# A change to a kernel

A Trainium2 kernel in raw Bass. Each change is traced through the code before it is run; then its result is given, and at the end why.

## The inputs

The reference program's inputs, by name, type and shape:

~~~text
x: float32 [8, 128, 128]
ctx_1024: float32 [8, 120, 128]
L0_attn_Wqkv: float32 [384, 128]
L0_attn_Wg: float32 [16, 128]
L0_attn_bg: float32 [16]
L0_attn_Wb: float32 [16, 128]
L0_attn_bb: float32 [16]
L0_attn_Wout: float32 [128, 128]
L0_xattn_Wq: float32 [128, 128]
L0_xattn_bq: float32 [128]
L0_xattn_Wk: float32 [128, 128]
L0_xattn_bk: float32 [128]
L0_xattn_Wv: float32 [128, 128]
L0_xattn_bv: float32 [128]
L0_xattn_Wo: float32 [128, 128]
L0_xattn_bo: float32 [128]
L0_ffn_W1: float32 [128, 512]
L0_ffn_b1: float32 [512]
L0_ffn_quantum_phases: float32 [512]
L0_ffn_quantum_weights_real: float32 [512]
L0_ffn_quantum_weights_imag: float32 [512]
L0_ffn_W2: float32 [512, 128]
L0_ffn_b2: float32 [128]
L1_attn_W_in: float32 [128, 512]
L1_attn_b_in: float32 [512]
L1_attn_W_x: float32 [256, 32]
L1_attn_b_x: float32 [32]
L1_attn_W_dt: float32 [256, 256]
L1_attn_b_dt: float32 [256]
L1_attn_W_out: float32 [256, 128]
L1_attn_b_out: float32 [128]
L1_attn_A_log: float32 [256, 16]
L1_attn_D_param: float32 [256]
L1_xattn_gamma_media: float32 [128]
L1_xattn_beta_media: float32 [128]
L1_xattn_gamma_lat: float32 [128]
L1_xattn_beta_lat: float32 [128]
L1_xattn_Wq: float32 [128, 1024]
L1_xattn_bq: float32 [1024]
L1_xattn_Wkv: float32 [128, 2048]
L1_xattn_bkv: float32 [2048]
L1_xattn_Wo: float32 [1024, 128]
L1_xattn_bo: float32 [128]
L1_ffn_W_r: float32 [128, 128]
L1_ffn_W_k: float32 [128, 128]
L1_ffn_W_v: float32 [128, 128]
L1_ffn_mu_r: float32 [128]
L1_ffn_mu_k: float32 [128]
~~~

## The kernel

This version passes the check below. Parts that the changes do not touch are left out, as marked.

~~~python
from contextlib import ExitStack
import numpy as np
import concourse.bass as bass
from concourse import mybir
F32 = mybir.dt.float32
BF16 = mybir.dt.bfloat16
ALU = mybir.AluOpType
ACT = mybir.ActivationFunctionType
AX = mybir.AxisListType
P = 128
B, T, D = 8, 128, 128
BT = B * T
HB = B // 2
BANK = 512
H, DH = 16, 8
C = 8
NC = T // C
TC = 120
NM = TC // 16
NK = NM * 16
FF = 512
NF = FF // P
DI = 256
NH = DI // P
NS = 16
XH = 8
KV = TC + T
EPS = 1e-5
TWO_PI = float(2 * np.pi)
PI_F = float(np.nextafter(np.float32(np.pi), np.float32(0)))
ROUND = 1.5 * 2.0 ** 23
PACKS = {
    "first": [("w_qkvgb", 3 * D + 2 * H), ("gate_bias", 2), ("xT", BT), ("ident", P)],
    "early": [("w_out0", D), ("wq0", D), ("wk0", D), ("wv0", D), ("wo0", D), ("bq0", 1), ("bk0", 1),
              ("bv0", 1), ("mask_k", NK), ("mask_v", D), ("ctxT", B * TC)],
    "fold": [("wq1T", XH * D), ("wk1T", XH * D), ("wv1T", XH * D), ("wo1", XH * D), ("bq1", XH), ("bv1", XH)],
    "late": [("w1", FF), ("b1", NF), ("theta", NF), ("w_re", NF), ("w_im", NF), ("w2", NF * D), ("w_in", 2 * DI),
             ("b_in", 2 * NH), ("w_x", NH * 2 * NS), ("w_dt", NH * DI), ("b_dt", NH), ("w_out", NH * D),
             ("a_log", NH * NS), ("d_skip", NH), ("b_x", 1), ("g_lat", 1), ("be_lat", 1),
             ("w_r", D), ("w_k", D), ("w_v", D), ("mu_r", 1), ("mu_k", 1),
# ... lines 41 to 46 stand in the diff
        out[name] = (at, n)
        at += n
    return out, at
def decoder(nc, first, x, early, context, fold, late, rows, out):
# ... lines 51 to 59 stand in the diff
        for pack in PACKS:
            cols, n = columns(pack)
            tiles[pack] = sb(f"{pack}_in", [P, n])
            for name, (at, w) in cols.items():
                where[name] = (pack, at, w)
        def W(name):
            pack, at, w = where[name]
            return tiles[pack][:, at:at + w]
        row_in = sb("rows_in", [P, len(ROWS), D])
        pick = sb("pick_wide", [3 * 2 * NS, 2 * NS, P], BF16)
        ident = W("ident")
        xrow = sb("xrow", [P, 2, B, D])
        xres = sb("xres", [P, B, D])
        xcol = sb("xcol", [P, B, T])
        key0 = sb("key0", [P, B, NK])
        val0 = sb("val0", [P, B, D])
        kvT = sb("kvT", [P, B, KV])
        kv_ctx = sb("kv_ctx", [P, B, D])
        kv_lat = sb("kv_lat", [P, B, D])
        fold_qk = sb("fold_qk", [P, XH, D])
        fold_vo = sb("fold_vo", [P, XH, D])
        fold_bq = sb("fold_bq", [P, XH])
        fold_bo = sb("fold_bo", [P, D])
        stats = sb("stats", [P, B, 6])
        mv = sb("mv", [P, B, 2])
        veps = sb("veps", [P, B])
        rstd = sb("rstd", [P, B])
# ... lines 87 to 94 left out
        ps = ctx.enter_context(nc.psum_tensor("ps", [P, 8 * BANK], F32))
# ... lines 96 to 108 left out
        def bank(k, n=1):
            return ps[:, k * BANK:(k + n) * BANK]
# ... lines 111 to 114 left out
        square = A(2 * T * DH)
        end = A.at
        A.at = 0
        sub_t = A(NC * 2 * DH * C)
# ... lines 119 to 123 left out
        Kend = A(T * DH).rearrange("p (c t j) -> p c t j", t=C, j=DH)
        NP = 2
        sub_p = A(NP * 2 * DH * C)
        assert A.at <= end
        A.at = end
        norm2 = A(2 * T)
        inv = A(2 * T)
        K = A(T * DH).rearrange("p (t j) -> p t j", j=DH)
        Q = A(T * DH).rearrange("p (t j) -> p t j", j=DH)
        gates = A(2 * T)
        decay = A(T * C).rearrange("p (c t i) -> p c t i", t=C, i=C)
        bdecay = A(T * C).rearrange("p (c t i) -> p c t i", t=C, i=C)
        gcum = A(T).rearrange("p (c t) -> p c t", t=C)
        bgcum = A(T).rearrange("p (c t) -> p c t", t=C)
        low = A(T * C).rearrange("p (c t i) -> p c t i", t=C, i=C)
        att = A(T * C).rearrange("p (c t i) -> p c t i", t=C, i=C)
        X = A(T * 2 * DH).rearrange("p (c t n) -> p c t n", t=C, n=2 * DH)
        U = A(T * DH).rearrange("p (c t i) -> p c t i", t=C, i=DH)
        state = A(NC * DH * DH).rearrange("p (c i j) -> p c i j", i=DH, j=DH)
        Qg = A(T * DH).rearrange("p (c t j) -> p c t j", t=C, j=DH)
        NR = NC // 2
        gram = A.at
        prod_o = A(2 * NR * DH * C * DH)
        gram_k = arena[:, gram:gram + NC * DH * C * (C - 1) // 2]
        gram_q = arena[:, gram + NC * DH * C * (C - 1) // 2:gram + NC * DH * C * C]
        osb, ot = K.rearrange("p t j -> p (t j)"), Q.rearrange("p t j -> p (t j)")
# ... lines 150 to 155 stand in the diff
        s2_q = A(BT)
        s2_max, s2_den, s2_rden = A(B * H), A(B * H), A(B * H)
        s2_e, s2_p = A(B * NK), A(B * NK)
        s2_pT, s2_oT = A(BT), A(BT)
        s3_ang = A(NF * BT).rearrange("p (n t) -> p n t", n=NF)
        s3_banks = (0, 2, 6, 4)
        s3_t = A(2 * BT).rearrange("p (n t) -> p n t", n=2)
        s3_act = A(NF * BT).rearrange("p (n t) -> p n t", n=NF)
        s3_th, s3_n, s3_sin, s3_cf, s3_bias = (sb(f"s3_{name}", [P, n * NF])[:] for name, n in
                                               (("th", 2), ("n", 2), ("sin", 2), ("cf", 1), ("bias", 1)))
        A = Arena()
        u4 = A(NH * BT).rearrange("p (n t) -> p n t", n=NH)
        gz = A(NH * BT).rearrange("p (n t) -> p n t", n=NH)
        dt = A(NH * BT).rearrange("p (n t) -> p n t", n=NH)
        dtu = A(NH * BT).rearrange("p (n t) -> p n t", n=NH)
        neg_a = A(NH * NS).rearrange("p (n s) -> p n s", n=NH)
        bc_f = A(BT)
        bc_r = A(BT)
        bc_mid = A(BT // 2).bitcast(BF16)
        bc_parts = A(BT // 2).bitcast(BF16)
        diag_d = A(NH * P).rearrange("p (n c) -> p n c", n=NH)
        fade = A(3 * BT).rearrange("p (n t) -> p n t", n=3)
        drive = A(3 * BT).rearrange("p (n t) -> p n t", n=3)
        hist = A(2 * BT).rearrange("p (n t) -> p n t", n=2)
        seen = A(2 * BT).rearrange("p (n t) -> p n t", n=2)
        c_wide = A(2 * BT).rearrange("p (n t) -> p n t", n=2)
# ... lines 182 to 197 left out
        def within_chunk(tt, c):
            return tt(prod_a[:, :, c % NR].rearrange("p j t i -> p t i j"), att[:, c].unsqueeze(2).to_broadcast([P, C, DH, C]),
                      U[:, c].rearrange("p j i -> p i j").unsqueeze(1).to_broadcast([P, C, DH, C]), ALU.mult)
        def substitute(tt, then, room, first_chunk, end, i):
            n, left, cs = end - first_chunk, C - 1 - i, slice(first_chunk, end)
            terms = room[:, 0:n * left * 2 * DH].rearrange("p (c t n) -> p c t n", c=n, t=left)
            then(tt(terms, low[:, cs, i + 1:, i:i + 1].to_broadcast([P, n, left, 2 * DH]),
                    X[:, cs, i:i + 1, :].to_broadcast([P, n, left, 2 * DH]), ALU.mult))
            return tt(X[:, cs, i + 1:, :], X[:, cs, i + 1:, :], terms, ALU.subtract)
        block = ctx.enter_context(nc.Block())
        @block.sync
        def _(sp):
# ... lines 210 to 213 left out
            sp.dma_start(tiles["early"][:], early).then_inc(S("early_in"), 16)
            sp.dma_start(kv_ctx[0:TC], context).then_inc(S("ctx_in"), 16)
# ... lines 216 to 223 left out
        def _(ve):
            count = [0]
            def step(ins):
                count[0] += 1
                ins.then_inc(S("vector_step"), 1)
            def join():
                ve.wait_ge(S("vector_step"), count[0])
            def then(ins):
                step(ins)
# ... lines 233 to 257 left out
            def statistics(batches, src):
                for b in batches:
                    step(nc.vector.bn_stats(stats[:, b], src[:, b]))
                join()
                for b in batches:
                    step(nc.vector.bn_aggr(mv[:, b], stats[:, b]))
                join()
            def norm_finish(n, part, batches, src, dst):
                ve.wait_ge(S("rstd"), halves(n, part))
                for b in batches:
                    ts(dst[:, b], src[:, b], mv[:, b, 0:1], rstd[:, b:b + 1],
                       ALU.subtract, ALU.mult).then_inc(S("normed"), 1)
                ve.wait_ge(S("normed"), normed(n, batches[-1] + 1))
            for b in range(1, B, 2):
                ve.wait_ge(S("qkv_mm"), b + 1)
                nc.vector.tensor_copy(qkvt[:, :, b], bank(b)[:, 0:3 * D + 2 * H].rearrange("p (n h) -> p n h", h=H)).then_inc(S("qkv_odd"), 1)
            for n in range(2):
                h = slice(n * T, (n + 1) * T)
                ve.wait_ge(S("square"), n + 1)
                nc.vector.tensor_reduce(norm2[:, h], square[:, n * T * DH:(n + 1) * T * DH].rearrange("p (t j) -> p t j", j=DH),
                                        AX.X, ALU.add).then_inc(S("square_sum"), 1)
                ve.wait_ge(S("square_sum"), n + 1)
                ts(norm2[:, h], norm2[:, h], 1e-24, None, ALU.max).then_inc(S("floored"), 1)
            for n, dst in ((0, K), (1, Q)):
                h = slice(n * T, (n + 1) * T)
                ve.wait_ge(S("norm_root"), n + 1)
                then(nc.vector.reciprocal(inv[:, h], norm2[:, h]))
                tt(dst, bank(2 * n, 2).rearrange("p (j t) -> p t j", j=DH),
                   inv[:, h].unsqueeze(2).to_broadcast([P, T, DH]), ALU.mult).then_inc(S("unit"), 1)
            ve.wait_ge(S("gates"), 2)
            ve.wait_ge(S("v_turned"), 1)
# ... lines 289 to 301 stand in the diff
                step(nc.vector.tensor_reduce(low[:, :, t, 0:t], rows_k[t - 1], AX.X, ALU.add))
            ve.wait_ge(S("decayed"), 4)
            join()
            tt(low, low, bdecay, ALU.mult).then_inc(S("low_ready"), 1)
            ve.wait_ge(S("low_ready"), 1)
            ve.wait_ge(S("w_start"), 1)
            ve.wait_ge(S("beta_v"), 1)
            for i in range(C - 1):
                ins = substitute(tt, then, sub_t, 0, NC - NP, i)
                if i < C - 2:
                    then(ins)
# ... lines 313 to 319 stand in the diff
                need[g] = count[0]
            def half_join(g):
                ve.wait_ge(S("vector_step"), need[g])
            rows_i = [slice(0, DH // 2), slice(DH // 2, DH)]
# ... lines 324 to 355 stand in the diff
            step(within_chunk(tt, c))
            ve.wait_ge(S("prods"), 2 * c + 1)
            step(nc.vector.tensor_reduce(parts[:, 0], prod_s[:, :, c % NR].rearrange("p j t i -> p t i j"), AX.X, ALU.add))
            join()
            then(nc.vector.tensor_reduce(parts[:, 1], prod_a[:, :, c % NR].rearrange("p j t i -> p t i j"), AX.X, ALU.add))
            tt(osb.rearrange("p (i t) -> p t i", i=DH)[:, c * C:], parts[:, 0], parts[:, 1], ALU.add).then_inc(S("osb_last"), 1)
            for n in range(2):
                ve.wait_ge(S("key0_mm"), n + 1)
                stt(key0[:, n * HB:(n + 1) * HB],
                    bank(n)[:, 0:HB * TC].rearrange("p (b t) -> p b t", b=HB)[:, :, 0:NK], W("bk0"),
                    W("mask_k").unsqueeze(1).to_broadcast([P, HB, NK]), ALU.add, ALU.mult).then_inc(S("key0"), 1)
            ve.wait_ge(S("o_rows_mm"), 2 * 4)
            nc.vector.tensor_copy(ot.rearrange("p (n i) -> p i n", i=DH)[:, 4:],
                                  bank(7).rearrange("p (i n) -> p i n", i=4)).then_inc(S("o_rows_second"), 1)
            for n in range(2):
                ve.wait_ge(S("val0_mm"), n + 1)
                tt(val0[0:NK, n * HB:(n + 1) * HB], bank(2 + n)[0:NK].rearrange("p (b c) -> p b c", b=HB),
                   W("mask_v")[0:NK].unsqueeze(1).to_broadcast([NK, HB, D]), ALU.mult).then_inc(S("val0"), 1)
            ve.wait_ge(S("o_cols_mm"), 2 * HB)
            nc.vector.tensor_copy(otT[:, 512:], bank(5)).then_inc(S("o_cols_second"), 1)
            norms(stage_norms(1, 6))
            ve.wait_ge(S("ctx_in"), 16)
            cr = kv_ctx
            for b in range(B):
                step(nc.vector.bn_stats(cstats[0:TC, b], cr[0:TC, b]))
            join()
            for b in range(B):
                step(nc.vector.bn_aggr(cmv[0:TC, b], cstats[0:TC, b]))
            join()
            ts(cveps[0:TC], cmv[0:TC, :, 1], EPS, None, ALU.add).then_inc(S("ctx_var"), 1)
            def by_head(ap, g):
                return ap[:, g * HB:(g + 1) * HB].unsqueeze(2).to_broadcast([P, HB, NM, H])
            s2m, s2d, s2r = (ap.rearrange("p (b h) -> p b h", h=H) for ap in (s2_max, s2_den, s2_rden))
            s2e, s2p = (ap.rearrange("p (b m h) -> p b m h", b=B, h=H) for ap in (s2_e, s2_p))
            for g in range(2):
                h = slice(g * HB, (g + 1) * HB)
                ve.wait_ge(S("score0"), (g + 1) * HB)
                sc = bank(2 + g).rearrange("p (b n) -> p b n", b=HB)[:, :, 0:NK]
                then(nc.vector.tensor_reduce(s2m[:, h], sc.rearrange("p b (m h) -> p b h m", h=H), AX.X, ALU.max))
                tt(s2e[:, h], sc.rearrange("p b (m h) -> p b m h", h=H), by_head(s2m, g),
                   ALU.subtract).then_inc(S("score0_shift"), 1)
            for g in range(2):
                h = slice(g * HB, (g + 1) * HB)
                ve.wait_ge(S("exp0"), g + 1)
                then(nc.vector.tensor_reduce(s2d[:, h], s2e[:, h].rearrange("p b m h -> p b h m"), AX.X, ALU.add))
# ... lines 401 to 403 left out
            for b in range(B):
                ts(kv_ctx[0:TC, b], cr[0:TC, b], cmv[0:TC, b, 0:1], crstd[0:TC, b:b + 1],
# ... lines 406 to 435 left out
            for g in range(2):
# ... lines 437 to 441 left out
                step(nc.vector.tensor_copy(bc_parts[32:64, h], bc_mid[0:32, h]))
                then(tt(bc_r[0:32, h], bc_r[0:32, h], bc_mid[0:32, h], ALU.subtract))
                nc.vector.tensor_copy(bc_parts[64:96, h], bc_r[0:32, h]).then_inc(S("bc_parts"), 1)
            for n in range(NH):
# ... lines 446 to 448 left out
                if n == 0:
# ... lines 450 to 452 left out
                    step(tt(dt[:, 0], dt[:, 0], dtu[:, 0], ALU.add))
# ... lines 454 to 456 left out
            for n in range(NH):
                if n:
                    ve.wait_ge(S("exp_lost"), 1)
                    ve.wait_ge(S("dt_relu"), 2)
                    step(tt(dt[:, 1], dt[:, 1], dtu[:, 1], ALU.add))
# ... lines 462 to 505 left out
            def shift(k):
# ... lines 507 to 509 left out
                then(nc.vector.tensor_reduce(mx, sim, AX.X, ALU.max))
# ... lines 511 to 525 left out
            def mix(part):
# ... lines 527 to 529 left out
                for n in range(2):
                    step(ts(mixed[:, n, h], xpad[:, h, 0:T], omm[:, n:n + 1], None, ALU.mult))
# ... lines 532 to 543 left out
            for k in range(2 * B):
# ... lines 545 to 547 left out
                tt(pr, pr, s5_rden[:, k % 2].unsqueeze(2).to_broadcast([P, 4, KV]), ALU.mult).then_inc(S("prob5"), 1)
# ... lines 549 to 578 left out
        def _(po):
            count = [0]
            def step(ins):
                count[0] += 1
                ins.then_inc(S("pool_step"), 1)
            def join():
                po.wait_ge(S("pool_step"), count[0])
            def then(ins):
                step(ins)
# ... lines 588 to 594 left out
            step(nc.gpsimd.memset(decay.rearrange("p c t i -> p c (t i)")[:, :, 0::C + 1], 1.0))
# ... lines 596 to 598 left out
            po.wait_ge(S("gates"), 2)
            for t in range(1, C):
                ins = tt(decay[:, :, t, 0:t], decay[:, :, t - 1, 0:t],
                         alpha[:, :, t:t + 1].to_broadcast([P, NC, t]), ALU.mult)
# ... lines 603 to 606 left out
            tt(gcum, decay[:, :, :, 0], alpha[:, :, 0:1].to_broadcast([P, NC, C]), ALU.mult).then_inc(S("decayed"), 1)
# ... lines 608 to 610 left out
            tt(bdecay, decay, beta.unsqueeze(3).to_broadcast([P, NC, C, C]), ALU.mult).then_inc(S("decayed"), 1)
            po.wait_ge(S("decayed"), 4)
            po.wait_ge(S("unit"), 1)
            tt(X[:, :, :, DH:], K.rearrange("p (c t) j -> p c t j", t=C),
               bgcum.unsqueeze(3).to_broadcast([P, NC, C, DH]), ALU.mult).then_inc(S("w_start"), 1)
            po.wait_ge(S("unit"), 2)
            Kc = K.rearrange("p (c t) j -> p c t j", t=C)
            Qc = Q.rearrange("p (c t) j -> p c t j", t=C)
            at = 0
            for t in range(C):
                n = NC * (t + 1) * DH
                tt(gram_q[:, at:at + n].rearrange("p (c i j) -> p c i j", i=t + 1, j=DH),
                   Qc[:, :, t:t + 1, :].to_broadcast([P, NC, t + 1, DH]), Kc[:, :, 0:t + 1, :],
                   ALU.mult).then_inc(S("gram_q"), 1)
                at += n
            po.wait_ge(S("square_sum"), 2)
            po.wait_ge(S("v_turned"), 1)
            tt(Kend, Kc, decay[:, :, C - 1, :].unsqueeze(3).to_broadcast([P, NC, C, DH]), ALU.mult).then_inc(S("k_end"), 1)
            step(tt(Qg, Qc, gcum.unsqueeze(3).to_broadcast([P, NC, C, DH]), ALU.mult))
            po.wait_ge(S("low_ready"), 1)
            po.wait_ge(S("w_start"), 1)
            po.wait_ge(S("beta_v"), 1)
            for i in range(C - 1):
                ins = substitute(tt, then, sub_p, NC - NP, NC, i)
                if i < C - 2:
                    then(ins)
            ins.then_inc(S("solved_last"), 1)
            po.wait_ge(S("att_raw"), C)
            tt(att, att, decay, ALU.mult).then_inc(S("att_ready"), 1)
            po.wait_ge(S("att_ready"), 1)
            join()
            po.wait_ge(S("unit"), 2)
            po.wait_ge(S("solved"), 1)
            for c in range(NC):
                if c:
                    po.wait_ge(S("state_ready"), 2 * c)
                if c >= NR:
                    po.wait_ge(S("o_mm"), c - NR + 1)
# ... lines 649 to 655 stand in the diff
                po.wait_ge(S("var"), halves(n, g))
                tt(rstd[:, h], veps[:, h], mhalf[:, h], ALU.pow).then_inc(S("rstd"), 1)
            def residual(n, g, bias):
                h = slice(g * HB, (g + 1) * HB)
                po.wait_ge(S("normed"), normed(n - 1, (g + 1) * HB))
                tt(xres[:, h], xrow[:, (n - 1) % 2, h], bias.unsqueeze(1).to_broadcast([P, HB, D]),
                   ALU.add).then_inc(S("residual"), 1)
            po.wait_ge(S("late_in"), 16)
            step(ts(s3_th[:, 0:NF], W("theta"), 1.0, None, ALU.mult))
            step(ts(s3_th[:, NF:], W("theta"), TWO_PI / 4, None, ALU.add))
            join()
            then(ts(s3_n, s3_th, 1 / TWO_PI, ROUND, ALU.mult, ALU.add))
            then(ts(s3_n, s3_n, ROUND, None, ALU.subtract))
            then(ts(s3_sin, s3_n, 6.28125, None, ALU.mult))
            then(tt(s3_th, s3_th, s3_sin, ALU.subtract))
            then(ts(s3_sin, s3_n, TWO_PI - 6.28125, None, ALU.mult))
            then(tt(s3_th, s3_th, s3_sin, ALU.subtract))
            ts(s3_th, s3_th, PI_F, -PI_F, ALU.min, ALU.max).then_inc(S("theta"), 1)
            po.wait_ge(S("theta"), 1)
            then(ts(s3_bias, W("b1"), 0.1, None, ALU.mult))
            tt(s3_bias, s3_bias, s3_th[:, 0:NF], ALU.add).then_inc(S("theta"), 1)
            po.wait_ge(S("rows_in"), 16)
            po.wait_ge(S("fold_bo_sum"), 1)
            tt(fold_bo[:], fold_bo[:], row_in[:, ROWS.index("bo1")], ALU.add).then_inc(S("fold_bo"), 1)
            power(1, 0)
            power(1, 1)
            residual(2, 0, row_in[:, ROWS.index("bo0")])
            residual(2, 1, row_in[:, ROWS.index("bo0")])
            po.wait_ge(S("ctx_var"), 1)
            tt(crstd[0:TC], cveps[0:TC], mhalf[0:TC], ALU.pow).then_inc(S("ctx_rstd"), 1)
            po.wait_ge(S("theta_sin"), 1)
            step(tt(s3_n[:, 0:NF], s3_sin[:, NF:], W("w_re"), ALU.mult))
            step(tt(s3_n[:, NF:], s3_sin[:, 0:NF], W("w_im"), ALU.mult))
# ... lines 689 to 711 left out
            then(tt(kv_ctx[0:TC], kv_ctx[0:TC],
                    row_in[0:TC, ROWS.index("g_med")].unsqueeze(1).to_broadcast([TC, B, D]), ALU.mult))
            tt(kv_ctx[0:TC], kv_ctx[0:TC], row_in[0:TC, ROWS.index("be_med")].unsqueeze(1).to_broadcast([TC, B, D]),
# ... lines 715 to 738 left out
            then(tt(kv_lat[:], kv_lat[:], row_in[:, ROWS.index("g_lat")].unsqueeze(1).to_broadcast([P, B, D]), ALU.mult))
            tt(kv_lat[:], kv_lat[:], row_in[:, ROWS.index("be_lat")].unsqueeze(1).to_broadcast([P, B, D]),
# ... lines 741 to 747 left out
                    po.wait_ge(S("var"), halves(n, part))
                    tt(rstd[:, first:last], veps[:, first:last], mhalf[:, first:last], ALU.pow).then_inc(S("rstd"), 1)
        @block.scalar
        def _(ac):
            act = nc.scalar.activation
            tables = [0]
            def table_of(function):
                if tables[0]:
                    ac.wait_ge(S("table"), tables[0])
                act(table[:], ident[:, 0:1], function).then_inc(S("table"), 1)
                tables[0] += 1
            def columns_out(n, g):
                ac.wait_ge(S("turned"), (n - 1) * B + HB * (g + 1))
                act(xcol[:, g * HB:(g + 1) * HB], bank(6 + g).rearrange("p (b t) -> p b t", b=HB),
                    ACT.Copy).then_inc(S("xcol"), 1)
            for b in range(0, B, 2):
                ac.wait_ge(S("qkv_mm"), b + 1)
                act(qkvt[:, :, b], bank(b)[:, 0:3 * D + 2 * H].rearrange("p (n h) -> p n h", h=H), ACT.Copy).then_inc(S("qkv_even"), 1)
            ac.wait_ge(S("gates_turned"), 1)
            for n, dst in enumerate((gates[:, 0:T], gates[:, T:])):
                act(dst, bank(6)[:, n * T:(n + 1) * T], ACT.Sigmoid, bias=W("gate_bias")[:, n:n + 1]).then_inc(S("gates"), 1)
            for n in range(2):
                ac.wait_ge(S("kq_turned"), n + 1)
                act(square[:, n * T * DH:(n + 1) * T * DH].rearrange("p (t j) -> p j t", j=DH),
                    bank(2 * n, 2).rearrange("p (j t) -> p j t", j=DH), ACT.Square).then_inc(S("square"), 1)
            for n in range(2):
# ... lines 774 to 779 stand in the diff
            ac.wait_ge(S("fold_bo_mm"), 1)
            act(fold_bo[:], bank(5)[:, 0:D], ACT.Copy).then_inc(S("fold_bo_sum"), 1)
            ac.wait_ge(S("fold_bq_mm"), 1)
# ... lines 783 to 788 stand in the diff
                k, n = (6, at) if t < C - 1 else (7, 0)
                ac.wait_ge(S("att_mm"), 1 if t < C - 1 else 2)
                act(att[:, :, t, 0:t + 1], bank(k)[:, n:n + NC * (t + 1)].rearrange("p (c i) -> p c i", i=t + 1),
                    ACT.Copy).then_inc(S("att_raw"), 1)
                at += NC * (t + 1)
            def outputs_out(g):
                n = (NR - g) * C
                ac.wait_ge(S("o_mm"), NR * (g + 1) - g)
# ... lines 797 to 816 stand in the diff
            ac.wait_ge(S("o_rows_mm"), 4)
            act(ot.rearrange("p (n i) -> p i n", i=DH)[:, 0:4],
                bank(6).rearrange("p (i n) -> p i n", i=4), ACT.Copy).then_inc(S("o_rows"), 1)
            ac.wait_ge(S("o_cols_mm"), HB)
            act(otT[:, 0:512], bank(4), ACT.Copy).then_inc(S("o_cols"), 1)
            for g in range(2):
                columns_out(1, g)
                ac.wait_ge(S("q0_mm"), g + 1)
                act(s2_q[:, g * 512:(g + 1) * 512], bank(g), ACT.Identity, bias=W("bq0")).then_inc(S("q0"), 1)
            for g in range(2):
                e = s2_e[:, g * HB * NK:(g + 1) * HB * NK]
                ac.wait_ge(S("score0_shift"), g + 1)
                act(e, e, ACT.Exp, scale=float(DH) ** -0.5).then_inc(S("exp0"), 1)
            ac.wait_ge(S("theta"), 1)
            act(s3_sin, s3_th, ACT.Sin).then_inc(S("theta_sin"), 1)
            for g in range(2):
                ac.wait_ge(S("probT0_mm"), HB * (g + 1))
                act(s2_pT[0:NK, g * 512:(g + 1) * 512], bank(4 + g)[0:NK], ACT.Copy).then_inc(S("probT0"), 1)
            for g in range(2):
                ac.wait_ge(S("o0_mm"), HB * (g + 1))
                act(s2_oT[:, g * 512:(g + 1) * 512], bank(g), ACT.Identity, bias=W("bv0")).then_inc(S("o0"), 1)
            def angle(k, blocks=(0, 1)):
                for m in blocks:
                    f = 2 * (k % 2) + m
                    ac.wait_ge(S("hid_mm"), 2 * k + m + 1)
                    act(s3_ang[:, k, m * 512:(m + 1) * 512], bank(s3_banks[k] + m), ACT.Identity,
# ... lines 843 to 884 left out
            for g in range(2):
                ac.wait_ge(S("z_mm"), 2 + g + 1)
                act(gz[:, 1, g * 512:(g + 1) * 512], bank(4 + g), ACT.Copy).then_inc(S("z_second"), 1)
# ... lines 888 to 890 left out
            act(na, na, ACT.Copy, scale=-1.0).then_inc(S("neg_a"), 1)
            ac.wait_ge(S("fade_zero"), 1)
            ac.wait_ge(S("neg_a"), 2)
            def wide(s):
# ... lines 895 to 897 left out
                act(b_wide[:, s % 2], bank(4, 2), ACT.Copy).then_inc(S("b_wide"), 1)
# ... lines 899 to 901 left out
                act(c_wide[:, s % 2], bank(6, 2), ACT.Copy).then_inc(S("c_wide"), 1)
# ... lines 903 to 919 left out
            for g in range(2):
                ac.wait_ge(S("ctxT5_mm"), HB * (g + 1))
                act(kvT[:, g * HB:(g + 1) * HB, 0:TC], bank(g).rearrange("p (b t) -> p b t", b=HB)[:, :, 0:TC],
                    ACT.Copy).then_inc(S("kvT_ctx"), 1)
            for g in range(2):
                ac.wait_ge(S("fold_vo_mm"), 4 * (g + 1))
                act(fold_vo[:, 4 * g:4 * g + 4], bank(2 + g).rearrange("p (h c) -> p h c", h=4), ACT.Copy).then_inc(S("fold_vo"), 1)
            def latents_out(g):
                ac.wait_ge(S("turned"), 3 * B + HB * (g + 1))
                act(kvT[:, g * HB:(g + 1) * HB, TC:], bank(6 + g).rearrange("p (b t) -> p b t", b=HB), ACT.Identity,
# ... lines 930 to 943 left out
            def turned_out(j):
# ... lines 945 to 947 left out
                act(s5_pT[0:TC, j % 2, 0], bank(4)[0:TC], ACT.Copy).then_inc(S("probT5_ctx"), 1)
            def mixed_out(j):
# ... lines 950 to 952 left out
                act(s5_z[:, j % 2], bank(6), ACT.Copy).then_inc(S("z5"), 1)
# ... lines 954 to 959 left out
            def columns6_out(part):
                first, last = PARTS[part]
                ac.wait_ge(S("turned"), 4 * B + last)
                act(xpad[:, first:last, 1:], bank(2 * part)[:, 0:(last - first) * T].rearrange("p (b t) -> p b t", t=T),
                    ACT.Copy).then_inc(S("xpad"), 1)
# ... lines 965 to 995 left out
        def _(pe):
            mm, turn = nc.tensor.matmul, nc.tensor.transpose
            xT = W("xT").rearrange("p (b t) -> p b t", b=B)
            def stay_awake(n, k):
                for _ in range(n):
                    mm(bank(k)[:, 0:256], ident, W("xT")[:, 0:256], start=True, stop=True)
# ... lines 1002 to 1004 left out
                    turn(bank(6, 2)[:, b * T:(b + 1) * T], xrow[:, n % 2, b], ident).then_inc(S("turned"), 1)
            pe.wait_ge(S("first_in"), 16)
            for b in range(B):
                if b == HB:
                    pe.wait_ge(S("second_in"), 16)
                mm(bank(b)[:, 0:3 * D + 2 * H], xT[:, b], W("w_qkvgb"), start=True, stop=True).then_inc(S("qkv_mm"), 1)
            pe.wait_ge(S("qkv_even"), B // 2)
            pe.wait_ge(S("qkv_odd"), B // 2)
            for m in range(2):
                ins = turn(bank(6)[:, m * T:(m + 1) * T], qkvt[:, 3 * DH + m].rearrange("p b h -> p (b h)"), ident)
            ins.then_inc(S("gates_turned"), 1)
            for n, (k, sem) in enumerate(((1, "kq_turned"), (0, "kq_turned"), (2, "v_turned"))):
                for j in range(DH):
                    ins = turn(bank(2 * n, 2)[:, j * T:(j + 1) * T],
                               qkvt[:, k * DH + j].rearrange("p b h -> p (b h)"), ident)
                ins.then_inc(S(sem), 1)
            pe.wait_ge(S("fold_in"), 16)
            pe.wait_ge(S("unit"), 2)
            fq, fk = (W(n).rearrange("p (h c) -> p h c", h=XH) for n in ("wq1T", "wk1T"))
            fv, fo = (W(n).rearrange("p (h c) -> p h c", h=XH) for n in ("wv1T", "wo1"))
            for h in range(XH):
                mm(bank(0, 2)[:, h * D:(h + 1) * D], fq[:, h], fk[:, h], start=True, stop=True).then_inc(S("fold_qk_mm"), 1)
            pe.wait_ge(S("beta_v"), 1)
            for h in range(XH):
                ins = mm(bank(4)[:, h:h + 1], fk[:, h], W("bq1")[:, h:h + 1], start=True, stop=True)
            ins.then_inc(S("fold_bq_mm"), 1)
            for h in range(XH):
# ... lines 1032 to 1047 stand in the diff
            for k, (at, end) in enumerate(((0, cells), (cells, cells + NC * C))):
                pe.wait_ge(S("gram_q"), C - 1 + k)
                for j in range(DH):
                    ins = mm(bank(6 + k)[:, 0:end - at], ident, gram_j[:, at:end, j], start=(j == 0), stop=(j == DH - 1))
                ins.then_inc(S("att_mm"), 1)
            pe.wait_ge(S("att_raw"), C)
            for c in range(0, NC - 1, 2):
                n_c = min(2, NC - 1 - c)
                at = c % NR * C * DH
                for n, pr in enumerate((prod_s, prod_a)):
                    pe.wait_ge(S("prods"), 2 * (c + n_c - 1) + n + 1)
                    for j in range(C):
                        ins = mm(bank(6 + c // NR)[:, at:at + n_c * C * DH], ident,
# ... lines 1061 to 1066 stand in the diff
                turn(bank(6, 2)[:, i * P:(i + 1) * P], osb[:, i * T:(i + 1) * T], ident).then_inc(S("o_rows_mm"), 1)
            pe.wait_ge(S("fold_bq"), 1)
            pe.wait_ge(S("fold_bo_sum"), 1)
            pe.wait_ge(S("o_rows"), 1)
            pe.wait_ge(S("o_rows_second"), 1)
            for b in range(B):
                turn(bank(4, 2)[:, b * T:(b + 1) * T], ot[:, b * D:(b + 1) * D], ident).then_inc(S("o_cols_mm"), 1)
            for b in range(B):
                if b % HB == 0:
                    pe.wait_ge(S("o_cols_second" if b else "o_cols"), 1)
                mm(bank(6, 2)[:, b * D:(b + 1) * D], otT[:, b * T:(b + 1) * T], W("w_out0"),
                   start=True, stop=True).then_inc(S("projected"), 1)
            stay_awake(8, 4)
            pe.wait_ge(S("key0"), 2)
            pe.wait_ge(S("val0"), 2)
            for g in range(2):
                turn_half(1, g)
                pe.wait_ge(S("xcol"), 0 + g + 1)
                mm(bank(g), W("wq0"), xcol[:, g * HB:(g + 1) * HB], start=True, stop=True).then_inc(S("q0_mm"), 1)
            for b in range(B):
                if b % HB == 0:
                    pe.wait_ge(S("q0"), b // HB + 1)
                mm(bank(2, 2)[:, b * T:b * T + NK], s2_q[:, b * T:(b + 1) * T], key0[:, b],
                   start=True, stop=True).then_inc(S("score0"), 1)
            stay_awake(6, 0)
            for b in range(B):
                if b % HB == 0:
                    pe.wait_ge(S("prob0"), b // HB + 1)
                turn(bank(4, 2)[0:NK, b * T:(b + 1) * T], s2_p[:, b * NK:(b + 1) * NK], ident).then_inc(S("probT0_mm"), 1)
            for b in range(B):
                if b % HB == 0:
                    pe.wait_ge(S("probT0"), b // HB + 1)
                mm(bank(0, 2)[:, b * T:(b + 1) * T], val0[0:NK, b], s2_pT[0:NK, b * T:(b + 1) * T],
                   start=True, stop=True).then_inc(S("o0_mm"), 1)
            for b in range(B):
                if b % HB == 0:
                    pe.wait_ge(S("o0"), b // HB + 1)
                mm(bank(2, 2)[:, b * D:(b + 1) * D], s2_oT[:, b * T:(b + 1) * T], W("wo0"),
# ... lines 1105 to 1107 left out
            def hidden(k, blocks=(0, 1)):
                g = k // 2
                pe.wait_ge(S("xcol"), 2 + g + 1)
                for m in blocks:
                    f = 2 * (k % 2) + m
                    mm(bank(s3_banks[k] + m), W("w1")[:, f * P:(f + 1) * P], xcol[:, g * HB:(g + 1) * HB],
                       start=True, stop=True).then_inc(S("hid_mm"), 1)
            def project3(g):
                pe.wait_ge(S("act3"), NF * (g + 1))
                for b in range(g * HB, (g + 1) * HB):
                    for f in range(NF):
                        ins = mm(bank(0, 2)[:, b * D:(b + 1) * D], s3_act[:, f, b * T:(b + 1) * T], w2[:, f],
# ... lines 1120 to 1132 left out
            def project4(n, g, k, sem):
                mm(bank(k), W("w_in")[:, n * P:(n + 1) * P], xcol[:, g * HB:(g + 1) * HB],
# ... lines 1135 to 1143 left out
            for g in range(2):
                pe.wait_ge(S("u_in"), NH * (g + 1))
                for n in range(NH):
                    ins = mm(bank(4 + g)[0:32], wx[:, n], u4[:, n, g * 512:(g + 1) * 512], start=(n == 0), stop=(n == NH - 1))
                ins.then_inc(S("xdbl_mm"), 1)
            wdt = W("w_dt").rearrange("p (n d) -> p n d", n=NH)
            for m, k in enumerate((6, 0)):
                for g in range(2):
                    for n in range(NH):
                        ins = mm(bank(k + g), wdt[:, n, m * P:(m + 1) * P], u4[:, n, g * 512:(g + 1) * 512],
# ... lines 1154 to 1159 left out
            def widen(s):
                for n, sem in enumerate(("b_wide", "c_wide")):
                    if s:
                        pe.wait_ge(S(sem), s)
                    for g in range(2):
                        ins = mm(bank(4 + 2 * n + g), pick[:, n * NS + s], bc_parts[0:96, g * 512:(g + 1) * 512],
# ... lines 1166 to 1168 left out
            for n in range(NH):
# ... lines 1170 to 1173 left out
                for g in range(2):
                    mm(bank(2 * n + g), diag_d[:, n], u4[:, n, g * 512:(g + 1) * 512], start=True, stop=False)
# ... lines 1176 to 1180 left out
            for s in range(NS):
                if s + 2 < NS:
                    widen(s + 2)
                if s + 1 < NS:
                    for n in range(NH):
                        k = s * NH + n
                        pe.wait_ge(S("read_out"), k + 1)
                        for g in range(2):
                            ins = mm(bank(2 * n + g), ident, seen[:, k % 2, g * 512:(g + 1) * 512],
                                     start=False, stop=False)
                        ins.then_inc(S("seen_used"), 1)
            for g in range(2):
                for n in range(NH):
# ... lines 1194 to 1198 left out
                    mm(bank(2 * n + g), ident, seen[:, k % 2, g * 512:(g + 1) * 512],
                       start=False, stop=True).then_inc(S("y_mm"), 1)
            wo = W("w_out").rearrange("p (n c) -> p n c", n=NH)
            for b in range(B):
                if b % HB == 0:
                    pe.wait_ge(S("y_gated"), NH * (b // HB + 1))
                for n in range(NH):
                    ins = mm(bank(4, 2)[:, b * D:(b + 1) * D], yg[:, n, b * T:(b + 1) * T], wo[:, n],
# ... lines 1207 to 1210 left out
            for b in range(B):
                turn(bank(0, 2)[:, b * T:b * T + TC], kv_ctx[0:TC, b], ident[0:TC, 0:TC]).then_inc(S("ctxT5_mm"), 1)
            for h in range(XH):
                mm(bank(2, 2)[:, h * D:(h + 1) * D], fv[:, h], fo[:, h], start=True, stop=True).then_inc(S("fold_vo_mm"), 1)
# ... lines 1215 to 1219 left out
            def queries(g, k):
                pe.wait_ge(S("kvT_lat"), g + 1)
                for h in range(XH):
                    if h >= 4:
                        pe.wait_ge(S("q5"), g * XH + h - 3)
                    mm(bank(k + h % 4), fold_qk[:, h], kvT[:, g * HB:(g + 1) * HB, TC:],
# ... lines 1226 to 1231 left out
            def similar(k):
# ... lines 1233 to 1235 left out
                for h in range(4):
                    mm(bank(2 * (k % 2), 2)[:, h * 256:h * 256 + KV], s5_q[:, 4 * g + h, b * T:(b + 1) * T], kvT[:, b],
# ... lines 1238 to 1243 left out
            def mix6(part):
                first, last = PARTS[part]
                pe.wait_ge(S("mixed"), 2 * part + 1)
                mm(bank(2 * part + 1)[:, 0:(last - first) * T], W("w_k"), mixed[:, 0, first:last],
                   start=True, stop=True).then_inc(S("k6_mm"), 1)
                pe.wait_ge(S("mixed"), 2 * part + 2)
                for b in range(first, last):
                    mm(bank(2 * part)[:, (b - first) * D:(b - first + 1) * D], mixed[:, 1, b], W("w_r"),
                       start=True, stop=True).then_inc(S("r6_mm"), 1)
            def out6(part):
                first, last = PARTS[part]
                pe.wait_ge(S("k_act"), part + 1)
                for b in range(first, last):
                    mm(bank(2 * part + 1)[:, (b - first) * D:(b - first + 1) * D], kact[:, b * T:(b + 1) * T], W("w_v"),
                       start=True, stop=True).then_inc(S("kv_mm"), 1)
            def turn_probabilities(k):
# ... lines 1260 to 1263 left out
                for h in range(4):
                    turn(bank(4)[0:TC, h * T:(h + 1) * T], s5_p[:, k % 2, h, 0:TC], ident).then_inc(S("probT5_mm"), 1)
                    turn(bank(5)[:, h * T:(h + 1) * T], s5_p[:, k % 2, h, TC:], ident).then_inc(S("probT5_mm"), 1)
            def mix_context(j):
# ... lines 1268 to 1274 left out
                mm(bank(6), kv_ctx[0:TC, b], s5_pT[0:TC, j % 2, 0], start=True, stop=False)
                pe.wait_ge(S("probT5_lat"), j + 1)
                mm(bank(6), kv_lat[:, b], s5_pT[:, j % 2, 1], start=False, stop=True).then_inc(S("z5_mm"), 1)
# ... lines 1278 to 1282 left out
            for k in range(2 * B + 2):
                if 1 <= k < 2 * B - 1:
                    similar(k + 1)
                if k >= 2:
# ... lines 1287 to 1291 left out
                    for h in range(4):
                        ins = mm(bank(7)[:, (b % 4) * D:(b % 4 + 1) * D], s5_z[:, j % 2, h * T:(h + 1) * T],
# ... lines 1294 to 1311 left out
def layout(i):
# ... lines 1313 to 1325 left out
    v = {
# ... lines 1327 to 1331 left out
        "wq0": i["L0_xattn_Wq"].T, "wk0": i["L0_xattn_Wk"].T, "wv0": i["L0_xattn_Wv"].T, "wo0": i["L0_xattn_Wo"].T,
        "bq0": col(i["L0_xattn_bq"]), "bk0": col(i["L0_xattn_bk"]), "bv0": col(i["L0_xattn_bv"]),
        "mask_k": mask[:, :NK], "mask_v": mask.T,
        "ctxT": i["ctx_1024"].transpose(2, 0, 1).reshape(P, B * TC),
# ... lines 1336 to 1371 left out
~~~

## The check

Each version is built for the chip and then run in the instruction-level simulator with its race detector on. The run must end, and the outputs must be finite and agree with the reference within bounds. A version can fail by a data race, a semaphore race, a deadlock, NaN or inf, wrong values, a read of memory that it has not written, or a refusal by the build. The simulator fills memory that was never written with NaN and refuses most reads of bytes that still belong to an earlier tile. The race detector takes semaphore waits and drains, with what follows from them, as order. Queue order serves between TensorE's matmuls and transposes, except in the row-tile case below; on another engine it does not order a compute instruction's write after an earlier compute instruction's read, whatever the distance. It also counts as data races, when nothing orders them, two engines on one PSUM bank and 32-partition quadrant, reads included; two matmuls from different row tiles of one tiling mode into one bank and quadrant; and two Pool instructions in which different Q7 cores both read or both write the same 16 partitions, the cores being counted from each operand's start partition. A wait on an engine's compute instruction covers its earlier compute instructions. Most reads of SBUF or PSUM bytes last written under another tensor's name are refused, padding included.

## Change 1, to the kernel above

~~~diff
--- before.py
+++ after.py
@@ -41,6 +41,12 @@
              ("pick", 2 * NS)],
 }
 ROWS = ["bo0", "b2", "b_out", "bo1", "g_med", "be_med", "g_lat", "be_lat"]
+RIDES = {
+    "k_ps": ("square", 2),
+    "kend_ps": ("norm_root", 2),
+    "u_first": ("gates", 2),
+    "w_ps": ("qkv_even", B // 2),
+}
 def columns(pack):
     at, out = 0, {}
     for name, n in PACKS[pack]:
@@ -51,9 +57,12 @@
     with ExitStack() as ctx:
         sems = {}
         def S(name):
+            name = RIDES[name][0] if name in RIDES else name
             if name not in sems:
                 sems[name] = ctx.enter_context(nc.semaphore(name))
             return sems[name]
+        def after(name, n):
+            return S(name), RIDES[name][1] + n
         def sb(name, shape, dt=F32):
             return ctx.enter_context(nc.sbuf_tensor(name, shape, dt))
         where, tiles = {}, {}
@@ -150,6 +159,9 @@
         otT = low.rearrange("p c t i -> p (c t i)")
         alpha = gates[:, 0:T].rearrange("p (c t) -> p c t", t=C)
         beta = gates[:, T:2 * T].rearrange("p (c t) -> p c t", t=C)
+        w_ps = bank(0, 2).rearrange("p (c t j) -> p c t j", t=C, j=DH)
+        k_ps = bank(2, 2).rearrange("p (t j) -> p t j", j=DH)
+        kend_ps = bank(2, 2).rearrange("p (c t j) -> p c t j", t=C, j=DH)
         prods = prod_o.rearrange("p (n j c t i) -> p n j c t i", n=2, j=DH, c=NR, t=C)
         prod_s, prod_a = prods[:, 0], prods[:, 1]
         A = Arena()
@@ -289,13 +301,15 @@
             tt(X[:, :, :, 0:DH], bank(4, 2).rearrange("p (j c t) -> p c t j", j=DH, t=C),
                beta.unsqueeze(3).to_broadcast([P, NC, C, DH]), ALU.mult).then_inc(S("beta_v"), 1)
             ve.wait_ge(S("unit"), 2)
+            ve.wait_ge(*after("k_ps", 1))
             Kc = K.rearrange("p (c t) j -> p c t j", t=C)
+            Kp = k_ps.rearrange("p (c t) j -> p c t j", t=C)
             at, rows_k = 0, []
             for t in range(1, C):
                 n = NC * t * DH
                 rows_k.append(gram_k[:, at:at + n].rearrange("p (c i j) -> p c i j", i=t, j=DH))
                 at += n
-                step(tt(rows_k[-1], Kc[:, :, t:t + 1, :].to_broadcast([P, NC, t, DH]), Kc[:, :, 0:t, :], ALU.mult))
+                step(tt(rows_k[-1], Kc[:, :, t:t + 1, :].to_broadcast([P, NC, t, DH]), Kp[:, :, 0:t, :], ALU.mult))
             join()
             ve.wait_ge(S("cleared"), 4)
             for t in range(1, C):
@@ -313,7 +327,7 @@
             ins.then_inc(S("solved"), 1)
             ve.wait_ge(S("solved"), 1)
             ve.wait_ge(S("state_zero"), 1)
-            ve.wait_ge(S("k_end"), 1)
+            ve.wait_ge(*after("kend_ps", 1))
             need = [0, 0]
             def half_step(g, ins):
                 step(ins)
@@ -324,32 +338,34 @@
             HI = DH // 2
             for c in range(NC):
                 ut, st = u_terms[:, c % 2], s_terms[:, c % 2]
+                if c == 1:
+                    ve.wait_ge(*after("w_ps", 1))
                 if c == NC - NP:
-                    ve.wait_ge(S("solved_last"), 1)
+                    ve.wait_ge(*after("w_ps", 2))
                 if c:
                     for g, h in enumerate(rows_i):
                         ve.wait_ge(S("state_ready"), 2 * (c - 1) + g + 1)
-                        half_step(g, tt(ut[:, :, h, 0:DH], X[:, c, :, DH:].unsqueeze(2).to_broadcast([P, C, HI, DH]),
+                        half_step(g, tt(ut[:, :, h, 0:DH], w_ps[:, c].unsqueeze(2).to_broadcast([P, C, HI, DH]),
                                         state[:, c, h].unsqueeze(1).to_broadcast([P, C, HI, DH]), ALU.mult))
                     ve.wait_ge(S("u0_laid"), c)
                     for g, h in enumerate(rows_i):
                         half_join(g)
                         nc.vector.tensor_reduce(U[:, c, :, h], ut[:, :, h], AX.X, ALU.add).then_inc(S("u_ready"), 1)
-                else:
-                    nc.vector.tensor_copy(U[:, c], X[:, c, :, 0:DH]).then_inc(S("u_ready"), 2)
                 if c + 1 < NC:
                     for g, h in enumerate(rows_i):
-                        ve.wait_ge(S("u_ready"), 2 * c + g + 1 if c else 2)
+                        if c:
+                            ve.wait_ge(S("u_ready"), 2 * (c - 1) + g + 1)
+                        uc = U[:, c, :, h] if c else X[:, 0, :, h]
                         half_step(g, tt(st[:, h, :, 0:C],
-                                        U[:, c, :, h].rearrange("p t i -> p i t").unsqueeze(2).to_broadcast([P, HI, DH, C]),
-                                        Kend[:, c].rearrange("p t j -> p j t").unsqueeze(1).to_broadcast([P, HI, DH, C]),
+                                        uc.rearrange("p t i -> p i t").unsqueeze(2).to_broadcast([P, HI, DH, C]),
+                                        kend_ps[:, c].rearrange("p t j -> p j t").unsqueeze(1).to_broadcast([P, HI, DH, C]),
                                         ALU.mult))
                     ve.wait_ge(S("s_laid"), c + 1)
                     for g, h in enumerate(rows_i):
                         half_join(g)
                         nc.vector.tensor_reduce(state[:, c + 1, h], st[:, h], AX.X, ALU.add).then_inc(S("state_ready"), 1)
             ve.wait_ge(S("att_ready"), 1)
-            ve.wait_ge(S("u_ready"), 2 * NC)
+            ve.wait_ge(S("u_ready"), 2 * (NC - 1))
             c = NC - 1
             parts = u_terms[:, (c + 1) % 2].rearrange("p t i j -> p (t i j)")[:, 0:2 * C * DH].rearrange("p (n t i) -> p n t i", n=2, t=C)
             ve.wait_ge(S("o_mm"), NR)
@@ -649,7 +665,10 @@
                 tt(prod_s[:, :, c % NR].rearrange("p j t i -> p t i j"), Qg[:, c].unsqueeze(2).to_broadcast([P, C, DH, DH]),
                    state[:, c].unsqueeze(1).to_broadcast([P, C, DH, DH]), ALU.mult).then_inc(S("prods"), 1)
                 if c < NC - 1:
-                    po.wait_ge(S("u_ready"), 2 * (c + 1))
+                    if c:
+                        po.wait_ge(S("u_ready"), 2 * c)
+                    else:
+                        po.wait_ge(*after("u_first", 1))
                     within_chunk(tt, c).then_inc(S("prods"), 1)
             def power(n, g):
                 h = slice(g * HB, (g + 1) * HB)
@@ -774,6 +793,8 @@
                 ac.wait_ge(S("floored"), n + 1)
                 h = slice(n * T, (n + 1) * T)
                 act(norm2[:, h], norm2[:, h], ACT.Sqrt).then_inc(S("norm_root"), 1)
+            ac.wait_ge(S("unit"), 2)
+            act(k_ps, K, ACT.Copy).then_inc(S("k_ps"), 1)
             for g in range(2):
                 ac.wait_ge(S("fold_qk_mm"), 4 * (g + 1))
                 act(fold_qk[:, 4 * g:4 * g + 4], bank(g).rearrange("p (h c) -> p h c", h=4), ACT.Copy).then_inc(S("fold_qk"), 1)
@@ -783,6 +804,9 @@
             act(fold_bq[:], bank(4)[:, 0:XH], ACT.Copy).then_inc(S("fold_bq"), 1)
             ac.wait_ge(S("late_in"), 16)
             act(pick[:], W("pick")[0:96].unsqueeze(2).to_broadcast([96, 2 * NS, P]), ACT.Copy).then_inc(S("pick"), 1)
+            ac.wait_ge(S("low_ready"), 1)
+            ac.wait_ge(S("k_end"), 1)
+            act(kend_ps, Kend, ACT.Copy).then_inc(S("kend_ps"), 1)
             ac.wait_ge(S("cleared"), 4)
             at = 0
             for t in range(C):
@@ -797,20 +821,25 @@
                 act(osb.rearrange("p (i t) -> p i t", i=DH)[:, :, g * NR * C:g * NR * C + n],
                     bank(6 + g)[:, 0:n * DH].rearrange("p (t i) -> p i t", i=DH), ACT.Copy).then_inc(S("osb"), 1)
             ac.wait_ge(S("solved"), 1)
+            act(U[:, 0], X[:, 0, :, 0:DH], ACT.Copy).then_inc(S("u_first"), 1)
             for c in range(NC - 1):
                 if c == NC - 2:
                     outputs_out(0)
-                if c == NC - NP:
+                if c == 1:
+                    ac.wait_ge(S("fold_qk"), 2)
+                    act(w_ps[:, 0:NC - NP], X[:, 0:NC - NP, :, DH:], ACT.Copy).then_inc(S("w_ps"), 1)
+                if c == NC - NP - 1:
                     ac.wait_ge(S("solved_last"), 1)
+                    act(w_ps[:, NC - NP:], X[:, NC - NP:, :, DH:], ACT.Copy).then_inc(S("w_ps"), 1)
                 if c:
                     if c >= 3:
-                        ac.wait_ge(S("u_ready"), 2 * (c - 1))
+                        ac.wait_ge(S("u_ready"), 2 * (c - 2))
                     act(u_terms[:, c % 2, :, :, DH], X[:, c, :, 0:DH], ACT.Copy).then_inc(S("u0_laid"), 1)
                     ac.wait_ge(S("state_ready"), 2 * c)
                 else:
                     ac.wait_ge(S("state_zero"), 1)
                 act(s_terms[:, c % 2, :, :, C], state[:, c], ACT.Copy, scale=gcum[:, c, C - 1:C]).then_inc(S("s_laid"), 1)
-            ac.wait_ge(S("u_ready"), 2 * (NC - 2))
+            ac.wait_ge(S("u_ready"), 2 * (NC - 3))
             act(u_terms[:, (NC - 1) % 2, :, :, DH], X[:, NC - 1, :, 0:DH], ACT.Copy).then_inc(S("u0_laid"), 1)
             table_of(ACT.Exp)
             outputs_out(1)
@@ -1032,16 +1061,6 @@
                 ins = mm(bank(5)[:, 0:D], W("bv1")[:, h:h + 1].to_broadcast([P, P]), fo[:, h],
                          start=(h == 0), stop=(h == XH - 1))
             ins.then_inc(S("fold_bo_mm"), 1)
-            pe.wait_ge(S("fold_qk"), 2)
-            pe.wait_ge(S("early_in"), 16)
-            cT = W("ctxT").rearrange("p (b t) -> p b t", b=B)
-            for g in range(2):
-                mm(bank(g)[:, 0:HB * TC], W("wk0"), W("ctxT")[:, g * HB * TC:(g + 1) * HB * TC],
-                   start=True, stop=True).then_inc(S("key0_mm"), 1)
-            for g in range(2):
-                for b in range(g * HB, (g + 1) * HB):
-                    ins = mm(bank(2, 2)[0:NK, b * D:(b + 1) * D], cT[:, b, 0:NK], W("wv0"), start=True, stop=True)
-                ins.then_inc(S("val0_mm"), 1)
             pe.wait_ge(S("gates"), 2)
             cells = NC * C * (C - 1) // 2
             gram_j = gram_q.rearrange("p (n j) -> p n j", j=DH)
@@ -1061,6 +1080,17 @@
                                  pr[:, j, c % NR:c % NR + n_c].rearrange("p c t i -> p (c t i)"),
                                  start=(n == 0 and j == 0), stop=(n == 1 and j == C - 1))
                 ins.then_inc(S("o_mm"), n_c)
+            pe.wait_ge(S("fold_qk"), 2)
+            pe.wait_ge(S("early_in"), 16)
+            pe.wait_ge(S("u_ready"), 2 * (NC - 1))
+            cT = W("ctxT").rearrange("p (b t) -> p b t", b=B)
+            for g in range(2):
+                mm(bank(g)[:, 0:HB * TC], W("wk0"), W("ctxT")[:, g * HB * TC:(g + 1) * HB * TC],
+                   start=True, stop=True).then_inc(S("key0_mm"), 1)
+            for g in range(2):
+                for b in range(g * HB, (g + 1) * HB):
+                    ins = mm(bank(2, 2)[0:NK, b * D:(b + 1) * D], cT[:, b, 0:NK], W("wv0"), start=True, stop=True)
+                ins.then_inc(S("val0_mm"), 1)
             pe.wait_ge(S("osb"), 2)
             pe.wait_ge(S("osb_last"), 1)
             for i in range(DH):
~~~

### Trace

1. The diff, hunk by hunk.
 - `RIDES` plus `S`/`after`: four new names ride on old semaphores: `k_ps` on `square`, base 2; `kend_ps` on `norm_root`, base 2; `u_first` on `gates`, base 2; `w_ps` on `qkv_even`, base 4.
 - Views `w_ps` (banks 0-1), `k_ps` and `kend_ps` (banks 2-3), 1024 fp32 each.
 - Vector gram: the second operand becomes `Kp`, after `square` >= 3.
 - Vector recurrence: waits `norm_root` >= 3, `qkv_even` >= 5 and 6; reads `w_ps`, `kend_ps`; the U copy of chunk 0 is gone; `u_ready` is renumbered.
 - Pool: chunk 0 waits `gates` >= 3, later chunks `u_ready` 2c.
 - Scalar: copies into `k_ps`, `kend_ps`, `U[:, 0]`, and `w_ps` in two pieces; new `u_ready` counts.
 - PE: the key0/val0 block (banks 0-3) moves behind the `o_mm` loop and waits `u_ready` 30.

2. Can the shared semaphores be met by a wrong increment? `square` gets two increments from Scalar, then `k_ps` as its third, also from Scalar. `norm_root` and `gates` have the same pattern. `qkv_even` gets 4 in the first Scalar loop and then 5 and 6. Every increment is on one strict-FIFO engine, and the old waits ask for at most the old total. Waits at 3, 5 and 6 can be met only by the new copies. This closes.

3. `k_ps`. Scalar does `ac.wait_ge(S("unit"), 2)` and then writes banks 2-3. The last users are the Q transposes, Scalar's own square, and Vector's `tt(dst, bank(2 * n, 2)...)`, all complete by `unit` 2. PE's fold_qk works in banks 0-1, fold_bq and fold_bo in 4 and 5. Vector's `beta_v` reads banks 4-5. No bank is shared. `K` was written under `unit` 1. The gram `tt` has one PSUM input (`Kp`) and one SBUF input, which the Trainium skill allows for VectorE.

4. `K` is later `osb`, written by Scalar and Vector. Is Scalar's read of K ordered before those writes? Vector waits `square` >= 3 and later raises `low_ready`; Scalar now waits `low_ready` 1 before `outputs_out`. Ordered.

5. `kend_ps` overwrites `k_ps`. `ac.wait_ge(S("low_ready"), 1)` follows all rows_k multiplies, so Vector's reads have finished. `k_end` gives Pool's write of Kend. Does `low_ready` need a later Scalar instruction? It needs `decayed` 4 from Pool, `cleared` 4 and Vector's own steps; Pool's printed waits before k_end are `gates`, `unit`, `square_sum` and `v_turned`, all earlier on Scalar. The origin of `cleared` is partly in left-out lines; Scalar waited for it at the next line already. No cycle shows. Vector reads `kend_ps` after `norm_root` >= 3.

6. Renumbered `u_ready`. Chunk 1 posts 1 and 2; chunk c posts 2c-1 and 2c; chunk 15 ends at 30.
 - Vector's state step for c waits 2(c-1)+g+1: for c=1, 1 and 2; for c=14, 27 and 28. Matches.
 - Pool waits 2c: matches.
 - Scalar before writing `u_terms[c % 2]` needs chunk c-2 reduced, count 2(c-2): for c=3, 2. Matches. The tail needs chunk 13, count 26 = 2*(16-3). Matches.

7. Chunk 0. Scalar writes `U[:, 0]` from X after `solved` 1, and Pool reads it after `gates` 3. Vector uses `X[:, 0, :, h]`, columns 0:4 and 4:8, the same values that the copy held. This closes.

8. Moved PE block. PE waits `u_ready` 30; by then Vector's reads of `w_ps` (up to c=15) and `kend_ps` (up to c=14) precede that increment in its FIFO, and a wait covers earlier instructions. The `o_mm` loop needs `prods`, which Pool produces from `u_ready` and `state_ready` without PE's block. The consumers `key0_mm` and `val0_mm` come after `osb_last` on Vector, which needs `o_mm` from before the block. No cycle. The gram matmuls use banks 6 and 7, guarded by `gates` 2 and `qkv_odd`.

9. `w_ps`, first piece. At Scalar c=1, after `fold_qk` 2 and `solved`, `act(w_ps[:, 0:NC - NP], ...)` writes chunks 0-13. Vector reads nothing in banks 0-1 before `qkv_even` >= 5. PE's last write there is fold_qk, read out under `fold_qk`. Clean.

10. `w_ps`, second piece. Each chunk is 64 fp32, so chunks 0-7 lie in bank 0 and chunks 8-15 in bank 1. `act(w_ps[:, NC - NP:], ...)` writes floats 896-1023: bank 1, all four quadrants. Vector reads chunks 8-13 from that same bank. Is the write ordered against those reads?
 Scalar runs: c=12 waits `u_ready` 20, posts `u0_laid` 12, waits `state_ready` 24, posts `s_laid` 13. Then c=13 waits only `solved_last` 1 and writes bank 1.
 Vector runs: at the end of chunk 11 it posts `state_ready` 24; chunk 12 waits 23 and 24 and issues two `tt` reading `w_ps[:, 12]`, bank 1.
 Both sides are released by the same `state_ready` 24. Scalar has no wait on `u_ready` 23 or 24, which would show those reads done, before its write: the `c >= 3` wait of c=13, for 22, comes after the write and covers only chunk 11. `solved_last` is Pool's solve and says nothing of Vector's chunk 12.

11. Does Vector wait for the write instead? It waits `after("w_ps", 2)`, that is `qkv_even` >= 6, only at `c == NC - NP` = 14. In chunk 12 it stands at 5. Chunk 13 is open too: its `tt` needs `state_ready` 26, which needs `s_laid` 13, posted before the Scalar write; `u0_laid` 13 follows the write but is awaited only after the two `tt`. So the reads of `w_ps[:, 12]` and `w_ps[:, 13]` are both unordered with the write.

12. Do disjoint columns excuse it? The Trainium skill's PSUM page states that a Vector read and a Scalar write in one bank and quadrant collide even at disjoint columns, and that guards must go by bank and quadrant. The check counts it as a data race.

13. Remaining places. From chunk 14 Vector has waited for 6, and Scalar does not write banks 0-1 again in the recurrence. In banks 2-3, the only write during the recurrence precedes `norm_root` 3. Nothing else overlaps.

14. Forecast. Every count, alias and legality check closes; the single fault is Scalar's second `w_ps` copy into bank 1 against Vector's bank-1 reads for chunks 12 and 13. The missing order follows from the waits themselves, so a detector that goes by semaphore order should report it on any schedule. No earlier fault was found. A data race, as a PSUM bank conflict, is expected.

Verdict before the run: it fails with a data race (chance of passing: 5 in 100).

### Result

The version failed with a data race.

~~~text
PsumBankConflict: PSUM bank conflict (core 0): Activation WRITE(ps) and the earlier DVE READ(ps) both use PSUM bank 1, partitions 0-31, and nothing orders them: the earlier instruction is DVE instruction #136 and engine Activation is only synchronized with DVE instructions through #134.
Prior Instruction I-359 : DVE TensorTensor wait:S[state_ready]>=24 out=[dt.float32@arena_set+36:[[27000, 128], [72, 8], [9, 4], [1, 8]]] in=[dt.float32@ps_set+768:[[4096, 128], [8, 8], [0, 4], [1, 8]], dt.float32@arena_set+16416:[[27000, 128], [0, 8], [1, 32]]] op=AluOpType.mult  update:S[vector_step]++1
Current Instruction I-1828 : ACT Activation wait:S[solved_last]>=1 out=[dt.float32@ps_set+896:[[4096, 128], [1, 128]]] in=[dt.float32@arena_set+14344:[[27000, 128], [16, 16], [1, 8]], 0, 1, 0] func=ActivationFunctionType.Copy  update:S[qkv_even]++1
~~~

## Trying a fix

Steps 10 and 11 found it: DVE #136 reads `ps` at 768, which is `w_ps[:, 12]`, while Scalar, synchronized only through #134, writes from 896, both in bank 1. A repair has to place the write after chunk 12's reads and before chunk 13's.

~~~diff
--- before.py
+++ after.py
@@ -341,5 +341,5 @@
                 if c == 1:
                     ve.wait_ge(*after("w_ps", 1))
-                if c == NC - NP:
+                if c == NC - NP - 1:
                     ve.wait_ge(*after("w_ps", 2))
                 if c:
@@ -831,4 +831,5 @@
                 if c == NC - NP - 1:
                     ac.wait_ge(S("solved_last"), 1)
+                    ac.wait_ge(S("u_ready"), 2 * c)
                     act(w_ps[:, NC - NP:], X[:, NC - NP:, :, DH:], ACT.Copy).then_inc(S("w_ps"), 1)
                 if c:
~~~

At Scalar's c=13, `u_ready` 24 follows both chunk 12 reads, and Vector's chunk 13 reads now wait for `qkv_even` 6. The new waits bring a risk of deadlock, but `u_ready` 24 needs only `u0_laid` 12, posted in Scalar's previous turn, and `s_laid` 13 is posted before the write as well. No cycle shows. What remains is a second fault hidden behind the first, perhaps in left-out lines. Chance of passing: 86 in 100.

The patched version deadlocked.

~~~text
DeadlockException: Deadlock detected!
simulate(): machine quiescent with 53 timeline(s) still parked — deadlock:
  core 0 I-1466: parked on SemWait { wait: SyncWait { sync_type: semaphore, id: 131, ant_name: Some("u_ready"), wait_mode: sem_ge_imm, wait_value: Some(26), wait_reg: None }, receive_overhead_ns: 35 }
  core 0 I-1468: parked on DeviceAcquire { device: Engine { engine: Pool, component: WAIT_STAGE }, role: OTHER, parts: DeviceParts { mask: 65535, mode: 0 } }
  core 0 I-1829: parked on SemWait { wait: SyncWait { sync_type: semaphore, id: 131, ant_name: Some("u_ready"), wait_mode: sem_ge_imm, wait_value: Some(26), wait_reg: None }, receive_overhead_ns: 8 }
  core 0 I-1831: parked on DeviceAcquire { device: Engine { engine: Activation, component: WAIT_STAGE }, role: OTHER, parts: DeviceParts { mask: 65535, mode: 0 } }
[cut]
~~~

### A second try, on top of the first

The first try named the right fault, but its patch fell short: its count was wrong. The message shows two waits for `u_ready` at 26, I-1466 and I-1829; it names no engine for them and is cut. Scalar's added `ac.wait_ge(S("u_ready"), 2 * c)` stands at c=13, so it asks for 26. Chunk c posts 2c-1 and 2c, so chunk 12 ends at 24, and 26 belongs to chunk 13. Vector reaches chunk 13's reductions only after `qkv_even` 6, which Scalar's copy behind that very wait would post: a cycle. Pool's `po.wait_ge(S("u_ready"), 2 * c)` for chunk 13 also asks for 26, so it is likely the other parked wait and only a follower. The repair has to ask for chunk 12's count, 2 * (c - 1) = 24, which still covers both of its reads of `w_ps`.

~~~diff
--- before.py
+++ after.py
@@ -831,5 +831,5 @@
                 if c == NC - NP - 1:
                     ac.wait_ge(S("solved_last"), 1)
-                    ac.wait_ge(S("u_ready"), 2 * c)
+                    ac.wait_ge(S("u_ready"), 2 * (c - 1))
                     act(w_ps[:, NC - NP:], X[:, NC - NP:, :, DH:], ACT.Copy).then_inc(S("w_ps"), 1)
                 if c:
~~~

Count 24 needs Vector's chunk 12 reductions, which need `u0_laid` 12, posted in Scalar's turn c=12. Vector's state step then needs `s_laid` 13, from that same turn, and chunk 13 waits for the copy's `qkv_even` 6. After the copy Scalar posts `u0_laid` 13 and the chain goes on, so the cycle is gone. The bank 1 write lies between the two groups of reads. A later fault that neither run reached remains possible. Chance of passing: 88 in 100.

The patched version passed the check.

The run confirms that the write now has order on both sides and that the cycle is gone, in the simulator only; it was not run on a chip. The patch cures the fault and gives up the copy's overlap with the reads of `w_ps` for chunks 12 and 13; Vector's state step of chunk 12 may still run beside it. The first try's "has to place" is too strong: one copy at c=1 after `solved_last` would also order it. Its "No cycle shows" was false: its line asked for 26, not 24.

## Why change 1 failed

The deciding rule is in the check and on the Trainium skill's PSUM page: guard by bank and quadrant, even for disjoint columns. Before the change these operands were read from `X` in SBUF, where no bank rule applies, and Vector's wait for `solved_last` at chunk 14 covered Pool's part of the solve.

The first patch added a fault of its own: a wait must not ask for a count that can be reached only through an increment standing behind that same wait.

By the PSUM page an overlap on a chip raises `PSUM_COLLISION`: colliding reads mostly return wrong data, while a write that meets only reads, as the Scalar copy does here, landed intact when measured. Nothing in the failing version prevents that overlap.

The trace in hindsight. Step 10 decided it, and it holds. Step 11's claim about chunk 13 follows from the code, but the first message names only chunk 12's read.

Step 5 is false in "Pool's printed waits before k_end are `gates`, `unit`, `square_sum` and `v_turned`": `po.wait_ge(S("decayed"), 4)` is printed there too. Its "`decayed` 4 from Pool" rests partly on left-out lines, since only two of those increments are printed, and no increment of `cleared` is printed at all. Its "all earlier on Scalar" is false if it means who raises them: only `gates` is raised by Scalar, while `unit` and `square_sum` come from Vector and `v_turned` from PE. As a statement of order it holds: Scalar has by then waited for `unit` 2, for `floored` 2, which follows `square_sum` 2, and for `fold_qk_mm`, which PE raises after `v_turned`.

Step 9's "Vector reads nothing in banks 0-1 before `qkv_even` >= 5" holds only within the recurrence: the K normalisation, `tt(dst, bank(2 * n, 2)...)` with n=0, reads both banks earlier, and Scalar's wait for `unit` 2 orders that read before its write. The patched version keeps the waits of step 5 and runs to the end, which settles the doubt about a cycle there for the simulator.

To carry over. When operands are moved into PSUM and filled in several pieces, map each piece to its bank, and check that every access to it is ordered against every access, read or write, that another engine makes to the same bank and 32-partition quadrant, whatever the columns.
